# A change to a kernel

A Trainium2 kernel in raw Bass. Each change is traced through the code before it is run; then its result is given, and at the end why.

## The inputs

From the reference program:

~~~python
kernel_name = 'mk_conv_preact_d2_conv_nchw512_r2_0f2770'
~~~

The reference program's inputs, by name, type and shape:

~~~text
x: float32 [2, 256, 32, 32]
L0_conv_norm_w: float32 [256]
L0_conv_norm_b: float32 [256]
L0_conv_in_proj_w: float32 [1024, 256]
L0_conv_conv_w: float32 [512, 1, 4]
L0_conv_conv_b: float32 [512]
L0_conv_x_proj_w: float32 [48, 512]
L0_conv_dt_proj_w: float32 [512, 16]
L0_conv_dt_proj_b: float32 [512]
L0_conv_A_log: float32 [512, 16]
L0_conv_D: float32 [512]
L0_conv_out_proj_w: float32 [256, 512]
L1_conv_qkv_w: float32 [768, 256]
L1_conv_dw_w: float32 [768, 1, 5, 5]
L1_conv_pw_w: float32 [96, 8, 8]
L1_conv_proj_w: float32 [256, 512]
L1_conv_bn_gamma: float32 [256]
L1_conv_bn_beta: float32 [256]
L1_conv_bn_mean: float32 [256]
L1_conv_bn_var: float32 [256]
~~~

## The kernel

This version passes the check below. Parts that the changes do not touch are left out, as marked.

~~~python
from contextlib import ExitStack
import concourse.bass as bass
from concourse import mybir
ALU = mybir.AluOpType
ACT = mybir.ActivationFunctionType
F32 = mybir.dt.float32
BF16 = mybir.dt.bfloat16
P = 128
B = 2
C = 256
CT = C // P
HW = 32
L = HW * HW
HALF = 512
# ... lines 15 to 18 left out
XD = R + 2 * NS
# ... lines 20 to 23 left out
QN = 4
NQ = NS // QN
STEPS = BLOCKS * NQ * DT_
QC = 3 * C
QT = QC // P
HD = 8
PATCH_W = 4
EDGE = 2
AROWS = HW // 2 + EDGE
ACOLS = HW // PATCH_W + 1
AREA = AROWS * ACOLS
ROWBLOCKS = 3
GROUPS = P // HD
# ... lines 37 to 46 left out
def mamba_attention_kernel(nc, a, out):
    with ExitStack() as ctx:
# ... lines 49 to 84 left out
        PATCH = tuple(view(arena, 8 * AREA * s, 2, PATCH_W, AROWS, ACOLS) for s in range(3))
        TAKEN = tuple(view(arena, 5120 + GROUPS * B * AREA * s, GROUPS, B, AREA) for s in range(2))
        WCONV = tuple(view(arena, 15488 + 1536 * s, 8, ROWBLOCKS, HD, HD) for s in range(2))
        TAPW = view(arena, 18560, GROUPS, ROWBLOCKS, 2, PATCH_W)
# ... lines 89 to 104 left out
        small = sb("small", [P, QT * P])
        XPW = view(small, 0, DT_, XD)
        TAPR = view(small, 0, GROUPS, WINDOW)
        DTW = sb("DTW", [P, DI])
        VKS = [t.rearrange("p (i c) -> p i c", c=P) for t in (win_rest[:, 0:2 * P], win_rest[:, 2 * P:], DTW[:, 0:2 * P], DTW[:, 2 * P:])]
        cst = sb("cst", [P, 4, P])
        GRP8, ONES, IDENT, MASK = (cst[:, i, :] for i in range(4))
# ... lines 112 to 115 left out
        LATEQ = small[:, 576:768].rearrange("p (i k g q) -> p i k g q", i=QN, k=3, g=DT_)
        SELQ = sb("SELQ", [P, 2, 32])
        SUMQ = SELQ[:, 0]
        DTMAX = sb("DTMAX", [P, NG])
        COLS = sb("COLS", [P, 40])
        NW, NB = COLS[:, 0:2], COLS[:, 2:4]
        CW = COLS[:, 4:20].rearrange("p (t k) -> p t k", k=KC)
        CB, DTB, DD = COLS[:, 20:24], COLS[:, 24:28], COLS[:, 28:32]
        BNG, BNB, BNM, BNV = (COLS[:, 32 + 2 * i:34 + 2 * i] for i in range(4))
        PWR = sb("PWR", [P, QT * GROUPS, HD])
        ST = sb("ST", [P, 4, 2, 6])
        MV = sb("MV", [P, 4, 2])
        GM = sb("GM", [P, 4])
        GV = sb("GV", [P, 4])
        GR = sb("GR", [P, 4])
        EPSC = sb("EPSC", [P, 1])
        EPSA = sb("EPSA", [P, 1])
        INV = sb("INV", [P, 2])
        SHF = sb("SHF", [P, 2])
        KS = sb("KS", [P, 4])
        APROD = sb("APROD", [P, HW, HW])
        PS = ctx.enter_context(nc.psum_tensor("PS", [P, 8, HALF], F32))
        def pair(k):
            return PS[:, 2 * k:2 * k + 2, :].rearrange("p a b -> p (a b)")
        def bank(k, c):
            return PS[:, 2 * k + c, :]
        aprod = APROD[:, :, :].rearrange("p y x -> p (y x)")
        wpr_flat = WPR.rearrange("p t c -> p (t c)")
        TAPS = view(wpr_flat, 0, QT, HD, HD)
        taps_at = wpr_flat.offset
        RAW = (arena[:, 3888:4912], aprod)
        INVB = spare[:, 0:CT * P].rearrange("p (m c) -> p m c", m=CT)
        TMP = (spare[:, 0:HALF], spare[:, HALF:], arena[:, 19968:20480])
        DIAGB = tuple(tuple(t.rearrange("p (j c) -> p j c", c=P) for t in four) for four in (
            (wpr_flat[:, 0:HALF], wpr_flat[:, HALF:], aprod[:, 0:HALF], aprod[:, HALF:]),
            (mid[:, 17408:17920], mid[:, 17920:18432], mid[:, 19456:19968], mid[:, 19968:20480])))
        GN_PAIR = ((1, 0), (1, 3))
        MEAN_PAIR = ((3, 2), (2, 2))
        VAR_PAIR = ((1, 0), (1, 3))
        OP_PAIR = ((0, 1), (3, 0))
        def tapped(t, q):
            at = taps_at + HD * HD * t + q
            step = list(wpr_flat.ap[0])
            return bass.AP(wpr_flat.tensor, at, [step, [1, PATCH_W], [1, WINDOW]])
        def made(k):
            return MADE.index(k) if isinstance(k, tuple) else MADE[k]
        def is_q(n):
            return ORDER[n] < 2
        def qkv_pair(k):
            return (0, 1, 0, 3)[k] if k < 4 else 0
        def attend_pair(u):
            return (3, 0)[u % 2] if u < 8 else 3 if u == 8 else (1, 2, 3)[(u - 9) % 3]
        def attended(u):
            p, k, b, c = u // 8, u // 4 % 2, u // 2 % 2, u % 2
            return b, p + 2 * k, c
        def projected(v):
            return v // 8, v // 4 % 2, v // 2 % 2, v % 2
        def after(n, j):
            steps = {(0, 1): [("qkv", 4)], (0, 2): [("states", 0)], (0, 3): [("qkv", 5)],
                     (1, 0): [("states", 1)], (1, 1): [("qkv", 6)], (1, 3): [("qkv", 7)],
                     (2, 0): [("raw", 6)], (2, 1): [("states", 2), ("qkv", 8)], (2, 2): [("raw", 7), ("states", 3)], (2, 3): [("qkv", 9)],
                     (3, 0): [("raw", 8)], (3, 1): [("qkv", 10)], (3, 2): [("raw", 9)], (3, 3): [("qkv", 11)],
                     (4, 0): [("attend", 0), ("attend", 1)], (4, 1): [("attend", 2), ("attend", 3)],
                     (4, 2): [("attend", 4), ("attend", 5)], (4, 3): [("attend", 6), ("attend", 7), ("states", 4)],
                     (5, 0): [("project", 0), ("project", 1), ("states", 5)], (5, 1): [("states", 6), ("attend", 8)],
                     (5, 2): [("project", 2), ("project", 3), ("states", 7)], (5, 3): [("project", 4), ("project", 5)]}
            return steps.get((n, j), [])
        LAST = [("attend", 9), ("attend", 10), ("project", 6), ("project", 7), ("attend", 11), ("attend", 12), ("attend", 13),
                ("project", 8), ("project", 9), ("attend", 14), ("project", 10), ("project", 11), ("attend", 15)] + [("project", v) for v in range(12, 16)]
        def to_pixels():
            uses = [(k, half) for k in (0, 1, 2, 3) for half in range(2)]
            for n in range(QT):
                for j in range(CHUNKS):
                    q = CHUNKS * n + j
                    if q and not is_q((q - 1) // CHUNKS):
                        uses.append(q - 1)
                    uses += [(k, half) for what, k in after(n, j) if what == "raw" for half in range(2)]
            return uses
        PIXEL_USES = to_pixels()
        RAWS = [k for k in range(B * QT) if not is_q(MADE[k][0])]
# ... lines 196 to 206 stand in the diff
            xd_one xd_ps xd_rd bt_ps bt_rd v_ps sp_relu sp_abs sp_exp sp_ln um1_rd sp_corr sp_sum dt_rd dx_rd dxt_ps dxt_rd a0_rd
            zero_rd zero_d diagb_rd da_rd u_ps scan_rd carry_rd g_rd y_ps y_rd
            op_ps op_rd x1_rd
            pad_zero bn_ln bn_self bn_rd qkv_ps pad_rd q_rd tr_ps kv_rd one_set
            tap_mv wt_rd cv_ps cv_rd vk_ps ks_rd vks_rd nd_ps den_ln den_rd o_rd pr_ps pr_rd st_out""".split()
        S = {n: sem(n) for n in names}
        ld_crow = [S[f"ld_c{k}"] for k in range(2)]
        ld_taken = [S[f"ld_g{k}"] for k in range(4)]
        st_patch = [S[f"st_d{k}"] for k in range(3)]
        ld_q = [S[f"ld_q{k}"] for k in range(3)]
        dt_st = [S[f"dt_st{e}"] for e in range(NG)]
        ld_dt = [S[f"ld_dt{g}"] for g in range(DT_)]
        block = ctx.enter_context(nc.Block())
        PAIR_USERS = ("x3 z0 x6 x7 xd1 V4 V7 tr4 tr6 y0".split(),
                      "x2 x5 V1 tr0 tr1 V5 tr2 tr3 tr5 tr7 halves0 y1".split(),
                      "x1 xd0 z1 z2 z3 V3 V6 z7 u0".split(),
                      "x0 x4 V0 V2 z4 z5 rates0 z6 u1".split())
        LEFT_BY_HEAD = (("ln_lnv", 2), ("ln_lnv", 1), ("ln_cent", B * CT), ("ln_cent", CT))
        FIRST_BY_SCALAR = (0, 1, 2)
        COPIED = (4, 5)
        def pair_of(what, i):
            return next(k for k, users in enumerate(PAIR_USERS) if f"{what}{i}" in users)
        def freed(what, i):
            k = pair_of(what, i)
            at = PAIR_USERS[k].index(f"{what}{i}")
            if at == 0:
                name, value = LEFT_BY_HEAD[k]
                return S[name], value
            last = PAIR_USERS[k][at - 1]
            n = int(last[-1])
            name, value = {"x": ("c1_rd", n + 1), "z": ("zc_rd", COPIED.index(n) + 1) if n in COPIED else ("sz_rd", n + 1), "xd": ("bt_rd", n + 1),
                           "V": ("dt_rd", n + 1), "tr": ("dxt_rd", n + 1), "rates": ("quad_rd", 1), "halves": ("quad_rd", 2)}[last[:-1]]
            return S[name], value
        def tile_pair(what, i):
            return pair(pair_of(what, i))
        def conv_partials(e):
            return sum(KC - 2 if k in FIRST_BY_SCALAR else KC - 1 for k in range(e))
        def step_of(s):
            return s // (2 * NQ * DT_), s // (NQ * DT_) % 2, s // DT_ % NQ, s % DT_
        def dt(e):
            return DTS[e // DT_][:, e % DT_]
        def rates_of(b):
            return LATE[:, 0] if b else RATES
        def rates_at(b):
            return LATEQ[:, :, 0] if b else RATEQ
        @block.sync
        def _(sp):
            for b in range(B):
                sp.dma_start(X[:, b], a["x"][b].rearrange("(t p) l -> p t l", p=P)).then_inc(S[f"ld_x_b{b}"], 16)
            sp.dma_start(WIN[:, :, :], a["win"].rearrange("(t p) n -> p t n", p=P)).then_inc(S["ld_win"], 16)
            sp.dma_start(XPW[:, :, :], a["xpw"].rearrange("(t p) n -> p t n", p=P)).then_inc(S["ld_xp"], 16)
            sp.wait_ge(S["dtw_set"], 1)
            for c in range(2):
                sp.dma_start(DTW[64 * c:64 * c + R, :], a["dtw"]).then_inc(S["ld_dtw"], 16)
                sp.dma_start(DTW[64 * c + XD:64 * c + XD + 1, :].rearrange("z (g p) -> z g p", g=DT_),
                             a["cols"][:, 24:28].rearrange("(z p) g -> z g p", z=1), allow_slow_non_contiguous=True).then_inc(S["ld_dtw"], 16)
            sp.wait_ge(S["taps_zero"], 1)
# ... lines 264 to 270 stand in the diff
                    for c in range(2):
                        for y in range(2):
                            sp.dma_start(tap_rows[c, t * P:(t + 1) * P, PATCH_W * y:PATCH_W * y + PATCH_W, :], tapped(t, HD * y + PATCH_W * c)).then_inc(S["st_taps"], 16)
                sp.wait_ge(S["ld_mix"], 16)
                for c in range(2):
                    sp.dma_start(PWR[64 * c:64 * c + 64].rearrange("p g o -> p (g o)"), mix_rows.unsqueeze(1).broadcast_to([HD, HD, QC])).then_inc(S["ld_pw"], 16)
            spread_weights()
            def load_dt(k, g, n):
                b, h = divmod(k, 2)
                rows = dt_rows[DT_ * b + g].rearrange("(i c) l -> c i l", i=QN)[:, :, h * HALF:(h + 1) * HALF]
                sp.dma_start(DTR[k][g][32 * n:32 * n + 32], rows).then_inc(ld_dt[g], 16)
            def load_c(k):
                b, h, nq, _g = step_of(DT_ * k)
                for n in range(QN):
                    row = QN * nq + n
                    sp.dma_start(CROW[32 * n:32 * n + 32, k % 2, :],
                                 c_rows[b, row:row + 1, h * HALF:(h + 1) * HALF].broadcast_to([32, HALF])).then_inc(ld_crow[k % 2], 16)
            def store_c(b):
                sp.wait_ge(S["xd_rd"], 2 * b + 2)
                for c in range(2):
                    sp.dma_start(c_rows[b][:, c * HALF:(c + 1) * HALF], XDB[64 * c + R + NS:64 * c + XD, b, :]).then_inc(S["c_st"], 16)
            def store_dt(e):
                sp.wait_ge(S["dt_rd"], e + 1)
                sp.dma_start(dt_rows[e], dt(e)).then_inc(dt_st[e], 16)
            def first_dt(g):
                sp.wait_ge(dt_st[g], 16)
                for n in range(QN):
                    load_dt(0, g, n)
            store_c(0)
            store_dt(0)
            sp.wait_ge(S["c_st"], 32)
            load_c(0)
            load_c(1)
            first_dt(0)
            store_dt(1)
            first_dt(1)
            store_c(1)
            for e in range(2, NG):
                store_dt(e)
            for g in (2, 3):
                for e in (2 * g, 2 * g + 1):
                    sp.wait_ge(dt_st[e], 16)
                sp.wait_ge(S["dx_rd"], 2 * g + 2)
                sp.wait_ge(S["a0_rd"], 2 * g + 2)
                first_dt(g)
            sp.wait_ge(S["c_st"], 32 * B)
            spread = {}
            for m in range(QN * DT_):
                g, n = divmod(m, QN)
                spread.setdefault(QN * 13 + m * 5 // 4, []).append((1, g, n))
                spread.setdefault(QN * (20 + n) if g == 0 else QN * 29 + (m - QN) * 8 // 5, []).append((2, g, n))
                spread.setdefault(QN * 38 + 2 * m, []).append((3, g, n))
            for q in range(QN * STEPS):
                s, part = divmod(q, QN)
                k = s // DT_
                for half, g, n in spread.get(q, ()):
                    sp.wait_ge(S["da_rd"], q)
                    if half == 2 and g == 0:
                        sp.wait_ge(S["u_ps"], STEPS // 2)
                    if half == 3 and g == 1:
                        sp.wait_ge(S["u_ps"], STEPS)
                    if half == 3 and g >= 2:
                        sp.wait_ge(S["y_rd"], 2 * DT_)
                    load_dt(half, g, n)
                if part == 0 and s % DT_ == 2 and 0 < k < STEPS // DT_ - 1:
                    sp.wait_ge(S["g_rd"], DT_ * k)
                    load_c(k + 1)
                if q == QN * (STEPS * 3 // 4 + 2):
                    sp.wait_ge(S["da_rd"], QN * STEPS * 3 // 4)
                    sp.dma_start(WOUT[:, :, :], a["wout"].rearrange("(t p) n -> p t n", p=P)).then_inc(S["ld_wo"], 16)
            sp.wait_ge(S["u_ps"], 2 * STEPS)
            sp.dma_start(WPR, a["wpr"].rearrange("(t p) n -> p t n", p=P)).then_inc(S["ld_w1"], 16)
            sp.wait_ge(S["y_ps"], STEPS)
            sp.dma_start(WQ, a["wq"].rearrange("(t p) n -> p t n", p=P)).then_inc(S["ld_w1"], 16)
            for b in range(B):
                sp.dma_start(X[:, b], a["x"][b].rearrange("(t p) l -> p t l", p=P)).then_inc(S["ld_x1"], 16)
            def load_taps(n):
                t = ORDER[n]
                if n:
                    sp.wait_ge(S["tap_mv"], 2 * n)
                for c in range(2):
# ... lines 352 to 366 stand in the diff
                for pp in range(2):
                    rows = slice(GROUPS * (2 * j + pp), GROUPS * (2 * j + pp) + GROUPS)
                    for b in range(B):
# ... lines 370 to 376 stand in the diff
                take_patches(k, 0)
                take_patches(k, 1)
                if k == 0:
                    load_taps(1)
            for n in range(QT - 2):
                k = 2 * n + 4
                store_patches(k)
                take_patches(k, 0)
                load_taps(n + 2)
                store_patches(k + 1)
                take_patches(k, 1)
                take_patches(k + 1, 0)
                take_patches(k + 1, 1)
                if n == 1:
                    for j in range(CHUNKS):
                        store_q(2 * CHUNKS + j)
            for j in range(CHUNKS):
                store_q(5 * CHUNKS + j)
            for b in range(B):
                for m in range(CT):
                    sp.wait_ge(S["pr_rd"], 8 + 4 * b + 2 + m + 1)
                    sp.dma_start(out[b, m * P:(m + 1) * P, :], X[:, b, m]).then_inc(S["st_out"], 16)
            sp.wait_ge(S["st_out"], 16 * B * CT)
        @block.gpsimd
        def _(pool):
            pool.memset(EPSC[:, :], EPS).then_inc(S["eps_set"], 1)
            pool.memset(EPSA[:, :], EPS_ATT).then_inc(S["eps_set"], 1)
            pool.memset(DTW[:, :], 0.0).then_inc(S["dtw_set"], 1)
            pool.memset(wpr_flat[:, 0:QT * HD * HD], 0.0).then_inc(S["taps_zero"], 1)
            pool.memset(XDB[:, :, :], 1.0).then_inc(S["xd_one"], 1)
            pool.wait_ge(S["ld_cst"], 16)
            pool.wait_ge(S["ld_cols"], 16)
            pool.tensor_tensor(DIAGD, IDENT.unsqueeze(1).broadcast_to([P, DT_, P]),
                               DD.unsqueeze(2).broadcast_to([P, DT_, P]), ALU.mult).then_inc(S["diagd_rd"], 1)
            def correct(e):
                pool.wait_ge(S["sp_ln"], e + 1)
                pool.wait_ge(S["um1_rd"], e + 1)
                pool.tensor_tensor(LNB[:, e % 2], LNB[:, e % 2], UM1[e % 2], ALU.subtract).then_inc(S["sp_corr"], 1)
            def times_x(e):
                pool.wait_ge(S["xc_rd"], e + 1)
                pool.wait_ge(S["dt_rd"], e + 1)
                if e >= 2:
                    pool.wait_ge(S["dxt_ps"], e - 1)
                pool.tensor_tensor(DXB[:, e % 2], dt(e), XC[:, e], ALU.mult).then_inc(S["dx_rd"], 1)
            correct(0)
            times_x(0)
            correct(1)
            times_x(1)
            correct(2)
            correct(3)
            correct(4)
            times_x(2)
            correct(5)
            correct(6)
            times_x(3)
            correct(7)
            times_x(4)
            times_x(5)
            times_x(6)
            times_x(7)
            pool.wait_ge(S["dxt_ps"], NG - 1)
            pool.memset(mid[:, 16384 + HALF:16384 + HALF + 1], 0.0).then_inc(S["zero_d"], 1)
            for s in range(STEPS):
                b, h, nq, g = step_of(s)
                k = s // DT_
                pool.wait_ge(S["scan_rd"], 2 * s + 2)
                if h == 0:
                    pool.wait_ge(S["kept"], NQ * DT_ * b + DT_ * nq + g + 1)
                pool.wait_ge(ld_crow[k % 2], 16 * QN * (k // 2 + 1))
                pool.tensor_tensor(HB[s % 4], HB[s % 4], CROW[:, k % 2:k % 2 + 1, :].broadcast_to([P, QN, HALF]), ALU.mult).then_inc(S["g_rd"], 1)
            pool.wait_ge(S["u_ps"], 2 * STEPS)
            pool.wait_ge(S["scan_rd"], 2 * STEPS)
            pool.wait_ge(S["y_ps"], STEPS)
            def place_taps(n):
                pool.wait_ge(S["ld_tap"], 32 * (n + 1))
                if n:
                    pool.wait_ge(S["wt_rd"], 2 * ROWBLOCKS * n)
                rows = TAPR[:, :, 0:2 * ROWBLOCKS * HD - PATCH_W].rearrange("p g (k x) -> p g k x", x=PATCH_W)[:, :, ::2, :]
                for y in range(2):
                    pool.tensor_copy(TAPW[:, :, :, 1 - y, ::-1], rows[:, :, y::2, :]).then_inc(S["tap_mv"], 1)
            def mix_taps(h):
                n, half = divmod(h, 2)
# ... lines 459 to 461 left out
                pool.wait_ge(S["ld_pw"], 32)
                if h >= 2:
                    pool.wait_ge(S["cv_ps"], 2 * (h - 1))
                for y in range(ROWBLOCKS):
                    pool.tensor_tensor(WCONV[h % 2][:, :, y], TAPW[:, 8 * half:8 * half + 8, y].rearrange("p g y x -> p g (y x)").unsqueeze(2).broadcast_to(shape),
                                       PWR[:, GROUPS * t + 8 * half:GROUPS * t + 8 * half + 8, :].unsqueeze(3).broadcast_to(shape), ALU.mult).then_inc(S["wt_rd"], 1)
# ... lines 468 to 471 left out
            edges = arena[:, 0:3 * 8 * AREA]
# ... lines 473 to 478 left out
            for n in range(1, QT):
# ... lines 480 to 483 left out
        def _(act):
            act.dma_start(COLS[:, :], a["cols"]).then_inc(S["ld_cols"], 16)
            act.dma_start(cst[:, :, :], a["cst"]).then_inc(S["ld_cst"], 16)
            act.dma_start(AN[:, :, :], a["alogr"].rearrange("(g p) n -> p g n", p=P)).then_inc(S["ld_xp"], 16)
            act.dma_start(SELQ[:, :, :].rearrange("p k c -> p (k c)"), a["selr"]).then_inc(S["ld_sel"], 16)
            act.preload_act_table_set(LN_EXP)
            act.wait_ge(S["eps_set"], 2)
            def group_rstd(n):
                ph, b = divmod(n, B)
                cols = slice(CT * b, CT * b + CT)
# ... lines 494 to 511 left out
            act.wait_ge(S["ld_xp"], 32)
# ... lines 513 to 531 left out
            def take_xdbl(b):
                act.wait_ge(S["xd_ps"], b + 1)
                act.wait_ge(S["xd_one"], 1)
                for c in range(2):
                    rows = slice(64 * c, 64 * c + XD)
                    act.activation(XDB[rows, b], bank(pair_of("xd", b), 0)[rows, :], ACT.Copy).then_inc(S["xd_rd"], 1)
# ... lines 538 to 593 left out
            act.wait_ge(S["st_taps"], 16 * QT * 4)
# ... lines 595 to 635 left out
            exponential(6)
            diagonals(0, 1)
            logarithm(6)
            diagonals(0, 2)
            positive(7)
            half_way(2)
            absolute(7)
            half_way(3)
            exponential(7)
            take_rates()
            logarithm(7)
            diagonals(0, 3)
            silu_gate(4)
            take_dxt(2)
            silu_gate(5)
            silu_gate(6)
            silu_gate(7)
            act.preload_act_table_set(LN_EXP)
            def decay(q):
                s, p = divmod(q, 2)
                b, h, nq, g = step_of(s)
                if q >= 3:
                    act.wait_ge(S["scan_rd"], q - 2)
                if q < 3:
                    act.wait_ge(*((S["sp_sum"], NG - 1), (S["sp_sum"], NG), (S["dxt_ps"], NG - 1))[q])
                if p == 0 and nq == 0:
                    act.wait_ge(ld_dt[g], 16 * QN * (2 * b + h + 1))
                for i in (2 * p, 2 * p + 1):
                    at, first = (i - 2 * p) * HALF, i % 2
                    act.activation(DECAY[q % 3][:, at + first:at + HALF], DTR[2 * b + h][g][:, i, first:HALF], ACT.Exp,
                                   scale=rates_at(b)[:, i, g, nq:nq + 1]).then_inc(S["da_rd"], 1)
            def keep_last(s):
                b, h, nq, g = step_of(s)
                if h == 0:
                    act.wait_ge(S["scan_rd"], 2 * s + 2)
                    act.activation(CARRY[:, DT_ * b + g, nq, :], HB[s % 4][:, :, HALF - 1], ACT.Copy).then_inc(S["kept"], 1)
            half_way(4)
            half_way(5)
            decay(0)
            take_dxt(3)
            take_dxt(4)
            half_way(6)
            decay(1)
            half_way(7)
            decay(2)
            decay(3)
            take_dxt(5)
            keep_last(0)
            decay(4)
            take_dxt(6)
            decay(5)
            diagonals(1, 0)
            diagonals(1, 1)
            keep_last(1)
            decay(6)
            diagonals(1, 2)
            decay(7)
            diagonals(1, 3)
            for s in range(DT_, STEPS):
                k, g = divmod(s, DT_)
                keep_last(s - 2)
                decay(2 * s)
                if s == DT_:
                    take_dxt(7)
                elif s == DT_ + 1:
                    take_halves()
                if k + 1 < STEPS // DT_:
                    diagonals(k + 1, g)
                decay(2 * s + 1)
            squares(2)
            pixel_rstd(2)
            squares(3)
            group_rstd(2)
            pixel_rstd(3)
            act.activation(INV[:, :], BNV, ACT.Ln, bias=EPSC[:, :]).then_inc(S["bn_ln"], 1)
            act.wait_ge(S["bn_ln"], 1)
            act.activation(INV[:, :], INV[:, :], ACT.Exp, scale=-0.5).then_inc(S["bn_ln"], 1)
            def take_qkv(k):
                n, b = MADE[k]
                act.wait_ge(S["qkv_ps"], k + 1)
# ... lines 716 to 722 stand in the diff
                    act.activation(to[:, y, 2:4, 1:AROWS - 1, 0:ACOLS - 1], src[:, y, 0:2], ACT.Copy).then_inc(S["pad_rd"], 1)
                    act.activation(to[:, y, 0:2, 1:AROWS - 1, 1:ACOLS], src[:, y, 2:4], ACT.Copy).then_inc(S["pad_rd"], 1)
                if not is_q(n):
                    i = RAWS.index(k)
                    if i >= 2:
                        act.wait_ge(S["tr_ps"], PIXEL_USES.index((RAWS[i - 2], 1)) + 1)
                    act.activation(RAW[i % 2], pair(qkv_pair(k)), ACT.Copy).then_inc(S["raw_rd"], 1)
                if is_q(n):
                    act.wait_ge(S["pad_rd"], 4 * k + 4)
                    q = QR[b][:, ORDER[n]].rearrange("p (y x a b) -> p y x a b", y=2, x=PATCH_W, b=HW // PATCH_W)
                    for y in range(2):
                        act.activation(q[:, y, 0:2], to[:, y, 2:4, 1:AROWS - 1, 0:ACOLS - 1], ACT.Relu).then_inc(S["q_rd"], 1)
                        act.activation(q[:, y, 2:4], to[:, y, 0:2, 1:AROWS - 1, 1:ACOLS], ACT.Relu).then_inc(S["q_rd"], 1)
            def take_raw(k, half):
                n, b = MADE[k]
                e = PIXEL_USES.index((k, half))
                act.wait_ge(S["tr_ps"], e + 1)
                if n >= 3:
                    act.wait_ge(S["vk_ps"], b + 1)
                src = bank(2, e % 2).rearrange("p (k c) -> p k c", c=P)
                if ORDER[n] < 4:
                    act.activation(KT[:, b, 0, 4 * half:4 * half + 4, :], src, ACT.Relu).then_inc(S["kv_rd"], 1)
                else:
                    act.wait_ge(S["one_set"], 1)
                    act.activation(VT[:, b, 0, 4 * half:4 * half + 4, 0:P], src, ACT.Copy).then_inc(S["kv_rd"], 1)
            def take_conv(q):
                n, j = divmod(q, CHUNKS)
                e = PIXEL_USES.index(q)
                act.wait_ge(S["tr_ps"], e + 1)
                if n >= 3:
                    act.wait_ge(S["vk_ps"], 4)
                src = bank(2, e % 2).rearrange("p (b c r) -> p b c r", b=B, r=HD)
                cols = slice(32 * j, 32 * j + 32)
                if ORDER[n] < 4:
                    act.activation(KT[:, :, 1, :, cols].rearrange("p b r c -> p b c r"), src, ACT.Relu).then_inc(S["kv_rd"], 1)
                else:
                    act.activation(VT[:, :, 1, :, cols].rearrange("p b r c -> p b c r"), src, ACT.Copy).then_inc(S["kv_rd"], 1)
            def reciprocal(u):
                act.wait_ge(S["nd_ps"], 2 * u + 2)
                if u >= 2:
                    act.wait_ge(S["o_rd"], u - 1)
                act.activation(DEN[u % 2], bank(attend_pair(u), 1), ACT.Ln, bias=EPSA[:, :]).then_inc(S["den_ln"], 1)
                act.wait_ge(S["den_ln"], u + 1)
                act.activation(DEN[u % 2], DEN[u % 2], ACT.Exp, scale=-1.0).then_inc(S["den_rd"], 1)
            def act_steps(steps):
                for what, i in steps:
                    if what == "qkv":
                        take_qkv(i)
                    elif what == "raw":
                        take_raw(i, 0)
                        take_raw(i, 1)
                    elif what == "attend":
                        reciprocal(i)
            take_qkv(0)
            take_qkv(1)
            for k in (0, 1):
                take_raw(k, 0)
                take_raw(k, 1)
            group_rstd(3)
            act.preload_act_table_set(LN_EXP)
            take_qkv(2)
            take_qkv(3)
            for k in (2, 3):
                take_raw(k, 0)
                take_raw(k, 1)
            for n in range(QT):
                for j in range(CHUNKS):
                    q = CHUNKS * n + j
                    if q - 1 in PIXEL_USES:
                        take_conv(q - 1)
                    act_steps(after(n, j))
            act_steps(LAST)
        @block.tensor
        def _(pe):
            pe.wait_ge(S["ld_cst"], 16)
            def group_mean(n):
                ph, b = divmod(n, B)
                pe.wait_ge(S["gn_stat"], CT * (n + 1))
                pe.matmul(bank(GN_PAIR[ph][b], 0)[:, 0:CT], GRP8, MV[:, CT * b:CT * b + CT, 0], start=True, stop=True).then_inc(S["gn_mu_ps"], 1)
            def group_var(n):
# ... lines 803 to 852 left out
            def dt_preact(e):
# ... lines 854 to 856 left out
                for c in range(2):
                    rows = slice(64 * c, 64 * c + 64)
                    mm = pe.matmul(bank(pair_of("V", e), c), DTW[rows, g * P:(g + 1) * P], XDB[rows, b, :], start=True, stop=True)
# ... lines 860 to 882 left out
            pe.wait_ge(S["ld_win"], 16)
# ... lines 884 to 887 left out
            pe.wait_ge(S["ld_xp"], 32)
# ... lines 889 to 896 left out
            pe.wait_ge(S["ld_dtw"], 64)
# ... lines 898 to 945 left out
            def state_sum(s, c):
                b, h, nq, g = step_of(s)
                at = c * HALF // 2
                part = slice(at, at + HALF // 2)
# ... lines 950 to 963 left out
            pe.wait_ge(S["ld_sel"], 16)
# ... lines 965 to 990 left out
            pe.wait_ge(S["ld_wo"], 16)
# ... lines 992 to 1004 left out
            pe.wait_ge(S["ld_w1"], 32)
            def raw_by_pixel(k, half):
                n, b = MADE[k]
                e = PIXEL_USES.index((k, half))
                i = RAWS.index(k)
                pe.wait_ge(S["raw_rd"], i + 1)
                if e >= 2:
                    pe.wait_ge(S["kv_rd"], e - 1)
                for j in range(4):
                    at = (4 * half + j) * P
# ... lines 1015 to 1024 left out
            def conv(q):
                n, j = divmod(q, CHUNKS)
                half = j // 2
                if j % 2 == 0:
                    pe.wait_ge(S["wt_rd"], ROWBLOCKS * (2 * n + half + 1))
                    pe.wait_ge(ld_taken[2 * (n % 2) + half], 64 * (n // 2 + 1))
                if q >= 2:
                    pe.wait_ge(S["cv_rd"], q - 1)
                elif q == 0:
                    pe.wait_ge(S["wpr_rd"], 1)
                for pp in range(2):
                    for y in range(ROWBLOCKS):
                        for g in range(2):
                            at = 4 * j + 2 * pp + g
                            rows = TAKEN[n % 2][:, at, :, :].rearrange("p b (a x) -> p b a x", x=ACOLS)[:, :, y:y + HW // 2, 0:HW // PATCH_W]
                            w = WCONV[half][:, at % 8, y].rearrange("p o r -> p (o r)")
                            mm = pe.matmul(bank(1, q % 2)[64 * g:64 * g + 64, 256 * pp:256 * pp + 256], w, rows, start=(y == 0), stop=(y == ROWBLOCKS - 1))
                mm.then_inc(S["cv_ps"], 1)
            def states(s):
# ... lines 1044 to 1049 left out
                if s == 0:
                    pe.wait_ge(S["raw_rd"], 4)
# ... lines 1052 to 1062 left out
            def attend(u):
# ... lines 1064 to 1071 left out
                elif u == 9:
                    pe.wait_ge(S["cv_rd"], CHUNKS * QT)
# ... lines 1074 to 1082 left out
                if u == 1:
                    pe.wait_ge(S["pad_rd"], 4 * B * QT)
# ... lines 1085 to 1103 left out
            def qkv(k):
# ... lines 1105 to 1107 left out
                if k in (2, 4):
                    pe.wait_ge(S["pad_rd"], 4 * k - 4)
                    pe.wait_ge(S["raw_rd"], k - 1)
                elif k >= 5:
                    pe.wait_ge(S["pad_rd"], 4 * k)
                    pe.wait_ge(S["raw_rd"], sum(i < k for i in RAWS))
# ... lines 1114 to 1141 left out
            pe.wait_ge(S["inv_rd"], CT)
            pe.wait_ge(S["pad_rd"], 8)
            pe.wait_ge(S["raw_rd"], 2)
            for m in range(CT):
                mm = pe.matmul(bank(1, 0)[:, m * P:(m + 1) * P], INVB[:, m], IDENT, start=True, stop=True)
            mm.then_inc(S["inv_ps"], 1)
# ... lines 1148 to 1150 left out
            for n in range(QT):
# ... lines 1152 to 1159 left out
        def _(dve):
# ... lines 1161 to 1167 left out
            def group_deviation(n):
                ph, b = divmod(n, B)
                cols = slice(CT * b, CT * b + CT)
# ... lines 1171 to 1195 left out
            def pixel_scale(n):
                ph, b = divmod(n, B)
                dve.wait_ge(S["ln_rstd"], n + 1)
                for t in range(CT):
# ... lines 1200 to 1207 left out
                    else:
                        dve.tensor_scalar(xt, xt, CLAMP, -CLAMP, ALU.min, ALU.max).then_inc(S["ln_self"], 1)
                        dve.wait_ge(S["ln_self"], i + 2)
                        dve.wait_ge(S["ld_x1"], 32)
# ... lines 1212 to 1215 left out
            dve.wait_ge(S["ld_cst"], 16)
            dve.wait_ge(S["ld_cols"], 16)
# ... lines 1218 to 1301 left out
            def scan(s, p):
# ... lines 1303 to 1309 left out
                if p == 0 and s == 2:
                    dve.wait_ge(S["bt_ps"], B)
                    dve.wait_ge(S["v_ps"], NG)
                    dve.wait_ge(S["c_st"], 32 * B)
# ... lines 1314 to 1324 left out
            def gate(s):
# ... lines 1326 to 1328 left out
                part = slice(h * HALF, (h + 1) * HALF)
# ... lines 1330 to 1408 left out
            for m in range(CT):
                dve.tensor_scalar(INVB[:, m], ONES, INV[:, m:m + 1], float(C), ALU.mult, ALU.mult).then_inc(S["inv_rd"], 1)
            dve.wait_ge(S["inv_ps"], 1)
            dve.tensor_tensor(WPR, WPR, bank(1, 0)[:, 0:C].unsqueeze(1).broadcast_to([P, 4, C]), ALU.mult).then_inc(S["wpr_rd"], 1)
# ... lines 1413 to 1416 left out
            for n in range(QT):
# ... lines 1418 to 1421 left out
def constants():
# ... lines 1423 to 1425 left out
    cst = np.zeros((P, 4, P), np.float32)
    cst[:, 0] = same_head / HD
    cst[:, 1] = 1.0 / C
    cst[:, 2] = np.eye(P, dtype=np.float32)
    cst[:, 3] = same_head
    sumq = (p[:, None] % 32 == np.arange(32)[None, :]).astype(np.float32)
    maskq = (p[:, None] % 32 // HD == np.arange(32)[None, :] // HD).astype(np.float32)
    return cst, np.concatenate([sumq, maskq], axis=1), np.zeros((1, 16), np.float32)
def kernel(**inputs):
# ... lines 1435 to 1441 left out
    cst, selr, selb = constants()
# ... lines 1443 to 1447 left out
    laid = {
# ... lines 1449 to 1454 left out
        "cols": cols, "cst": cst, "selr": selr, "selb": selb.astype(_mybir.dt.np(BF16)),
# ... lines 1456 to 1458 left out
    for name, t in laid.items():
        t = _np.ascontiguousarray(t)
        arrays[f"in_{name}"] = t
        args[name] = nc.dram_tensor(f"in_{name}", t.shape, _mybir.dt.from_np(t.dtype), kind="ExternalInput").ap()
    out = nc.dram_tensor("out_0", (B, C, L), F32, kind="ExternalOutput").ap()
# ... lines 1464 to 1466 left out
~~~

## The check

Each version is built for the chip and then run in the instruction-level simulator with its race detector on. The run must end, and the outputs must be finite and agree with the reference within bounds. A version can fail by a data race, a semaphore race, a deadlock, NaN or inf, wrong values, a read of memory that it has not written, or a refusal by the build. The simulator fills memory that was never written with NaN and refuses most reads of bytes that still belong to an earlier tile. The race detector takes semaphore waits and drains, with what follows from them, as order. Queue order serves between TensorE's matmuls and transposes, except in the row-tile case below; on another engine it does not order a compute instruction's write after an earlier compute instruction's read, whatever the distance. It also counts as data races, when nothing orders them, two engines on one PSUM bank and 32-partition quadrant, reads included; two matmuls from different row tiles of one tiling mode into one bank and quadrant; and two Pool instructions in which different Q7 cores both read or both write the same 16 partitions, the cores being counted from each operand's start partition. A wait on an engine's compute instruction covers its earlier compute instructions. Most reads of SBUF or PSUM bytes last written under another tensor's name are refused, padding included.

## Change 1, to the kernel above

~~~diff
--- before.py
+++ after.py
@@ -196,11 +196,11 @@
         def stored(slot, upto):
             return 64 * sum(is_q(q // CHUNKS) and q % 3 == slot for q in range(upto))
         c_rows = nc.dram_tensor("c_rows", (B, NS, L), F32, kind="Internal").ap()
-        patch_rows = nc.dram_tensor("patch_rows", (B * QT, P * 8 * AREA + 8), F32, kind="Internal").ap()
+        patch_rows = nc.dram_tensor("patch_rows", (B * QT, P * 8 * AREA), F32, kind="Internal").ap()
         tap_rows = nc.dram_tensor("tap_rows", (2, QC, HD, WINDOW), F32, kind="Internal").ap()
         mix_rows = nc.dram_tensor("mix_rows", (HD, QC), F32, kind="Internal").ap()
         dt_rows = nc.dram_tensor("dt_rows", (NG, P, L), F32, kind="Internal").ap()
-        names = """ld_x_b0 ld_x_b1 ld_cst ld_cols ld_win ld_xp ld_dtw ld_taps st_taps st_end ld_mix ld_pw ld_tap ld_w1 ld_x1 ld_c0 ld_c1 ld_dt0 ld_dt1 ld_dt2 ld_dt3 ld_sel ld_wo ld_g0 ld_g1 ld_g2 ld_g3 st_d0 st_d1 st_d2 ld_q0 ld_q1 ld_q2 raw_rd inv_rd inv_ps wpr_rd taps_zero c_st dt_st0 dt_st1 dt_st2 dt_st3 dt_st4 dt_st5 dt_st6 dt_st7 eps_set dtw_set
+        names = """ld_x_b0 ld_x_b1 ld_cst ld_cols ld_win ld_xp ld_dtw ld_taps st_taps ld_mix ld_pw ld_tap ld_w1 ld_x1 ld_c0 ld_c1 ld_dt0 ld_dt1 ld_dt2 ld_dt3 ld_sel ld_wo ld_g0 ld_g1 ld_g2 ld_g3 st_d0 st_d1 st_d2 ld_q0 ld_q1 ld_q2 raw_rd inv_rd inv_ps wpr_rd taps_zero c_st dt_st0 dt_st1 dt_st2 dt_st3 dt_st4 dt_st5 dt_st6 dt_st7 eps_set dtw_set
             gn_bn gn_stat gn_mid gn_pre gn_mu_ps gn_dev gn_v gn_var_ps gn_ln gn_rstd gn_out
             ln_mu_ps ln_cent ln_sq ln_var_ps ln_lnv ln_rstd ln_self ln_out
             diagd_rd kept a_exp a_rd lim_inv rate_rd quad_ps quad_rd xi_ps c0_rd c1_self c1_rd xc_rd zi_ps zc_rd sz_rd
@@ -264,7 +264,6 @@
             for t in range(QT):
                 sp.dma_start(TAPS[:, t, 1:6, 3:8], a["dw"][t * P:(t + 1) * P].rearrange("p (y x) -> p y x", x=5)).then_inc(S["ld_taps"], 16)
             sp.dma_start(mix_rows.rearrange("i (g o) -> i g o", o=HD), a["pw"].rearrange("(g i) o -> i g o", i=HD)).then_inc(S["ld_mix"], 16)
-            sp.dma_start(patch_rows[:, P * 8 * AREA:], a["cst"][0:B * QT, 2, P - 8:]).then_inc(S["st_end"], 16)
             def spread_weights():
                 sp.wait_ge(S["ld_taps"], 16 * QT)
                 for t in range(QT):
@@ -352,15 +351,17 @@
                     sp.dma_start(TAPR[64 * c:64 * c + 64], tap_rows[c, t * P:(t + 1) * P].rearrange("(g i) r m -> (i r) g m", i=HD)).then_inc(S["ld_tap"], 16)
             def store_patches(k):
                 sp.wait_ge(S["pad_rd"], 4 * k + 4)
-                sp.dma_start(patch_rows[k, 0:P * 8 * AREA].rearrange("(p m) -> p m", p=P), PATCH[k % 3].rearrange("p y x a b -> p (y x a b)")).then_inc(st_patch[k % 3], 16)
+                for half in range(2):
+                    rows = slice(64 * half, 64 * half + 64)
+                    sp.dma_start(patch_rows[k].rearrange("(p m) -> p m", p=P)[rows], PATCH[k % 3].rearrange("p y x a b -> p (y x a b)")[rows]).then_inc(st_patch[k % 3], 16)
             def take_patches(k, half):
                 n, b = MADE[k]
-                sp.wait_ge(st_patch[k % 3], 16 * (k // 3 + 1))
+                sp.wait_ge(st_patch[k % 3], 32 * (k // 3) + 16 * half + 16)
                 if n >= 2:
                     sp.wait_ge(S["cv_ps"], CHUNKS * (n - 2) + 2 * half + 2)
                 for c in range(2):
-                    rows = patch_rows[k, c:c + P * 8 * AREA].rearrange("(g r m) -> r g m", g=GROUPS, m=AREA)
-                    sp.dma_start(TAKEN[n % 2][64 * c:64 * c + 64, 8 * half:8 * half + 8, b, :], rows[:, 8 * half:8 * half + 8, :]).then_inc(ld_taken[2 * (n % 2) + half], 16)
+                    rows = patch_rows[k].rearrange("(g r m) -> r g m", g=GROUPS, m=AREA)[:, 8 * half:8 * half + 8, c:c + AREA - 1]
+                    sp.dma_start(TAKEN[n % 2][64 * c:64 * c + 64, 8 * half:8 * half + 8, b, 0:AREA - 1], rows).then_inc(ld_taken[2 * (n % 2) + half], 16)
             def store_q(q):
                 n, j = divmod(q, CHUNKS)
                 sp.wait_ge(S["cv_rd"], q + 1)
@@ -370,7 +371,6 @@
                         at = (2 * pp + b) * P
                         sp.dma_start(QR[b][rows, 2 + ORDER[n], :], TMP[q % 3][:, at:at + P]).then_inc(ld_q[q % 3], 16)
             sp.wait_ge(S["st_taps"], 16 * QT * 4)
-            sp.wait_ge(S["st_end"], 16)
             load_taps(0)
             for k in range(4):
                 store_patches(k)
@@ -716,7 +716,7 @@
                 if k < 3:
                     act.wait_ge(S["pad_zero"], 4)
                 else:
-                    act.wait_ge(st_patch[k % 3], 16 * (k // 3))
+                    act.wait_ge(st_patch[k % 3], 32 * (k // 3))
                 src = pair(qkv_pair(k)).rearrange("p (a y b x) -> p y x a b", y=2, b=HW // PATCH_W, x=PATCH_W)
                 to = PATCH[k % 3]
                 for y in range(2):
~~~

### Trace

1. The diff, in order.
 - `patch_rows` loses its 8-word tail per row; each row is now P*8*AREA words.
 - `st_end` leaves the semaphore names.
 - The tail fill `sp.dma_start(patch_rows[:, P * 8 * AREA:], ...)` goes.
 - `store_patches` becomes two DMAs, partitions 0-63 and 64-127, each adding 16 to `st_patch[k % 3]`.
 - `take_patches` waits for `32 * (k // 3) + 16 * half + 16`, and its source and destination are cut to AREA - 1 words per area.
 - `sp.wait_ge(S["st_end"], 16)` goes.
 - ScalarE's wait before rewriting PATCH becomes `32 * (k // 3)`.

2. Sizes. AROWS = 16 + 2 = 18, ACOLS = 32 // 4 + 1 = 9, AREA = 162. QC = 768, QT = 6, B*QT = 12 rows. One row is 128 * 8 * 162 = 165888 words. GROUPS = 16, so `(g r m)` with m = 162 gives r = 165888 / (16*162) = 64. The destination has 64 partitions per c, so the shapes match.

3. Does anything still need the removed tail? The old read began at c, so for c = 1 it ran one word past the row, hence the extra words. The new read takes `c:c + AREA - 1`: m = 0..160 for c = 0 and 1..161 for c = 1. Both stay inside the area, so the allocation without a tail is not overrun. The printed uses of `st_end` were the fill and one wait, and both are gone.

4. Is the last word of each TAKEN area, now unwritten by these DMAs, read by a matmul? `conv` takes `[:, :, y:y + HW // 2, 0:HW // PATCH_W]` on an 18 by 9 view. With y = 2 the last row is 17 and the last column 7, giving 17*9 + 7 = 160. Word 161 is never read there. The unwritten word therefore brings no NaN into the convolution.

5. Values. Previously TAKEN word j for c held flat word c + j of the area, and now it holds the same for j = 0..160. Source [64, 8, 161] meets destination [64, 8, 161]. The content used is unchanged.

6. Does the half split match which rows a half-take reads? Group g covers 64*162 words, or 8 partitions of 8*162 words. Half 0 reads groups 0-7, partitions 0-63, written by the first store. Half 1 reads groups 8-15, partitions 64-127, written by the second. The mapping is exact, so each take depends on one store, or at least the code intends that.

7. The rewrite of PATCH. For k = 3, ScalarE waits for `st_patch[0]` >= 32. Only the two stores of k = 0 can have raised it, because the stores of k = 3 follow `sp.wait_ge(S["pad_rd"], 16)`, which needs k = 3's own copies. For k = 6 it needs 64, and for k = 11 it needs 96 on `st_patch[2]`, the totals of earlier stores. Every one of these is a full count, so slot reuse holds.

8. Now the take's wait for half 0. Run k = 0: SP waits for `pad_rd` >= 4, issues store A (rows 0-63, +16 on `st_patch[0]`), and at once issues store B (rows 64-127, +16 on `st_patch[0]`). No wait stands between them. Then `take_patches(0, 0)` waits for `32 * 0 + 0 + 16` = 16. The two DMAs in flight can supply 32 between them. Does 16 mean that A has landed?

9. Both come from SP, but issue order is not completion order. The Trainium skill's DMA page says that a DMA's semaphore is counted up by its engines separately as each one finishes, that completion is not FIFO per issuing engine, and that two in-flight DMAs sharing one semaphore can fill each other's count before the earlier has landed. With 64 partitions each store can spread over 16 engines. Eight increments from A and eight from B make 16, as would all 16 from B. So 16 does not identify A, and `take_patches(0, 0)` may read `patch_rows[0]` partitions 0-63 from bytes A has not written.

10. Could an earlier wait order the two stores? Between A and B the loop has only the slice and the `dma_start`. The opening `pad_rd` wait precedes both. ScalarE's wait on this semaphore belongs to a later k. Nothing separates the increments.

11. Half 1 of the same k waits for 32, the total of both stores, so that take is sound. A middle trip, k = 6 (n = 1 of the later loop): the base is 64, stores reach 80 and 96, and the half 0 take waits for 80 with both in flight. The last, k = 11: slot 2, base 96, waits for 112 and then 128. Every k repeats the ambiguous first wait, starting at k = 0. Before the change there was one store per k with waits 16, 32, 48, 64, so no wait fell between two increments in flight.

12. Comparable printed waits in unchanged code use totals: `ld_dtw` waits for 64 of four DMAs, `ld_taken` for 64 of four, `ld_pw` for 32 of two. The partial count on `st_patch` is the one added here.

13. Could the deadlock outcome apply instead? Each store adds its 16 in the end, so every count, up to 128, is reached. The wait values are satisfiable.

14. Weighing. Shapes, bounds, group mapping and slot reuse hold. The half 0 wait can be met by different increments on its first use, at k = 0. The possible early read of `patch_rows` is a consequence of the same fault; the wait itself is the ambiguous element, so a semaphore race is the expected first report, with a DRAM data race as the alternative label.

Verdict before the run: it fails with a semaphore race (chance of passing: 5 in 100).

### Result

The version failed with a semaphore race.

~~~text
SemaphoreRace: SP (I-354) waits for semaphore $126 st_d0 >= 16, which can be met by SP (I-351) (incremented it to 16) and also by SP (I-352) (incremented it to 32): on hardware the wait may pass after either.
~~~

## Trying a fix

Steps 8 and 9 found it: at k = 0 the half 0 take on SP waits for `st_d0` >= 16 while I-351 and I-352, the two stores, can each supply that count. Each half needs its own semaphore, so the early take survives; waiting for 32 would surrender it.

~~~diff
--- before.py
+++ after.py
@@ -214,4 +214,5 @@
         ld_taken = [S[f"ld_g{k}"] for k in range(4)]
         st_patch = [S[f"st_d{k}"] for k in range(3)]
+        st_rest = [sem(f"st_e{k}") for k in range(3)]
         ld_q = [S[f"ld_q{k}"] for k in range(3)]
         dt_st = [S[f"dt_st{e}"] for e in range(NG)]
@@ -354,8 +355,8 @@
                 for half in range(2):
                     rows = slice(64 * half, 64 * half + 64)
-                    sp.dma_start(patch_rows[k].rearrange("(p m) -> p m", p=P)[rows], PATCH[k % 3].rearrange("p y x a b -> p (y x a b)")[rows]).then_inc(st_patch[k % 3], 16)
+                    sp.dma_start(patch_rows[k].rearrange("(p m) -> p m", p=P)[rows], PATCH[k % 3].rearrange("p y x a b -> p (y x a b)")[rows]).then_inc((st_patch, st_rest)[half][k % 3], 16)
             def take_patches(k, half):
                 n, b = MADE[k]
-                sp.wait_ge(st_patch[k % 3], 32 * (k // 3) + 16 * half + 16)
+                sp.wait_ge((st_patch, st_rest)[half][k % 3], 16 * (k // 3 + 1))
                 if n >= 2:
                     sp.wait_ge(S["cv_ps"], CHUNKS * (n - 2) + 2 * half + 2)
@@ -717,5 +718,6 @@
                     act.wait_ge(S["pad_zero"], 4)
                 else:
-                    act.wait_ge(st_patch[k % 3], 32 * (k // 3))
+                    act.wait_ge(st_patch[k % 3], 16 * (k // 3))
+                    act.wait_ge(st_rest[k % 3], 16 * (k // 3))
                 src = pair(qkv_pair(k)).rearrange("p (a y b x) -> p y x a b", y=2, b=HW // PATCH_W, x=PATCH_W)
                 to = PATCH[k % 3]
~~~

Each slot and half now has one store in flight per count, and the store of k + 3 follows the takes of k on SP, so 16 * (k // 3 + 1) names one store. ScalarE waits for both halves before rewriting PATCH. Three semaphores are added: the printed names number 138, and `st_d0`, the 27th, is $126, so the new ones likely stay below 256. A left-out use of `st_patch` is the remaining risk. Chance of passing: 90 in 100.

The patched version passed the check.

The pass confirms that no wait is ambiguous any longer, and that the three added semaphores fit; the patched version was not run on a chip. The patch cures the fault: each half-take waits for its own store, and ScalarE waits for both. It keeps the split, the dropped tail and the early half 0 take, and costs three semaphores. Separate semaphores are one way rather than a need: one semaphore could also serve if the second store were issued only after the half 0 take's wait (not run). No hunk was tested alone. The remark on left-out uses of `st_patch` was a marked guess.

## Why change 1 failed

The rule is in the message: a wait must not be satisfiable by either of two increments when the one it does not count is ordered neither after the wait nor after the increments that it counts. The Trainium skill's DMA page gives its ground: a DMA's engines count separately, and completion is not FIFO per issuing engine. Before the change each patch was one store, and the slot's next store came only after ScalarE's rewrite, so each count named one DMA.

A chip could be harmed: the wait can pass before partitions 0-63 have landed in `patch_rows`, and the take would read stale data (not run).

The trace in hindsight. The forecast was right. Steps 8 and 9 decided it, and the message confirms them. One remark in step 9 is wrong: all 16 increments from B cannot arrive while A is still missing. By the Trainium skill's DMA page an increment lands only after every earlier write from its engine, and the two stores, alike in shape and both issued from SP, use the same engines. Eight increments from each store, with the other eight engines behind, remain a way for the wait to pass early. The failing result does not test the cut to AREA - 1 words, but the patched version keeps those lines, so that doubt is settled by its pass in the simulator. For the fault, neither deciding step rested on left-out lines.

To carry over. When one DMA is split into several that share a semaphore, check every wait for less than the new total: a partial count names no particular DMA unless the other increments are ordered after the wait, or after the increments that it counts.
